# A change to a kernel

A Trainium2 kernel in raw Bass. Each change is traced through the code before it is run; then its result is given, and at the end why.

## The kernel

This version passes the check below. Parts that the changes do not touch are left out, as marked.

~~~python
from contextlib import ExitStack, contextmanager
# ... lines 2 to 7 stand in the diff
AX = mybir.AxisListType
P = 128
BIG = 1.0e30
PART = 2
PARTS = 4
PITCH = 136
ROW = 68
def program(nc, x_in, src, dst, attr, etype, eweight, W1, b1, W2, b2, U1, c1, U2, c2, gW, gb, bn_g, bn_b,
            ln_g, ln_b, rel, qkv_w, qkv_b, out_w, out_b, out):
    N, D = x_in.shape
    E, A = attr.shape
    NREL = rel.shape[0]
    WN = 125
    NW = N // WN
    EJ = E // WN
    HEADS = 8
    HD = D // HEADS
    PER_TURN = PART * PARTS
    T = -(-((E + NW * (P - 1)) // P) // PER_TURN) * PER_TURN
    TURNS = T // PER_TURN
    NQ = T // PART
# ... lines 29 to 32 left out
    tables = [nc.dram_tensor(f"table{i}", (N, D), F32, kind="Internal").ap() for i in range(7)]
    tab_p, tab_h, tab_x0, tab_x1, tab_x2, tab_k, tab_v = tables
    by_window = lambda ap: ap.rearrange("(w p) d -> p w d", p=WN)
    by_lane = lambda ap: ap.rearrange("(l t) c -> l t c", l=P)
    outer = ExitStack()
    def keep(name, shape, dt=F32):
        return outer.enter_context(nc.sbuf_tensor(name, shape, dt))
    @contextmanager
    def stage(title):
        snap = nc.snapshot_sems()
        ctx = ExitStack()
        with ctx:
            def sb(name, shape, dt=F32):
                return ctx.enter_context(nc.sbuf_tensor(f"{title}_{name}", shape, dt))
            yield sb, lambda name: nc.alloc_semaphore(f"{title}_{name}")
# ... lines 48 to 65 stand in the diff
        def __call__(self, ins):
            self.n += 1
            ins.then_inc(self.sem, 1)
            self.eng.wait_ge(self.sem, self.n)
    with outer:
        PS = outer.enter_context(nc.psum_tensor("PS", [P, 8 * 512], F32))
        def bank(b, parts, cols, at=0):
# ... lines 73 to 76 left out
        H = keep("H", [WN, NW, D])
        acc = keep("acc", [WN, 2, NW * PITCH])
        accw = [acc[:, k, :].rearrange("p (w c) -> p w c", c=PITCH) for k in range(2)]
# ... lines 80 to 85 stand in the diff
        dmeta = keep("dmeta", [P, T + PER_TURN, 4])
        smeta = keep("smeta", [P, T + PER_TURN, 4])
        tmeta = keep("tmeta", [P, T + PER_TURN, 2])
# ... lines 89 to 94 left out
        W1b = keep("W1b", [A, D])
        W2s = keep("W2s", [D, D])
        U1a = keep("U1a", [D, D])
# ... lines 98 to 104 stand in the diff
        c1col = keep("c1col", [D, 1])
        vecs = keep("vecs", [WN, 6, D])
# ... lines 107 to 112 stand in the diff
            lower = sb("lower", [P, P])
# ... lines 114 to 120 stand in the diff
            ki = sb("ki", [WN, EJ], I32)
            place = sb("place", [WN, 2, EJ], I32)
# ... lines 123 to 127 left out
            meta = sb("meta", [WN, EJ, 8])
# ... lines 129 to 135 left out
            loaded, zero_ready, zeroed = sem("loaded"), sem("zero_ready"), sem("zeroed")
            const_made, consts = sem("const_made"), sem("consts")
            weights_in, turned, turned_out = sem("weights_in"), sem("turned"), sem("turned_out")
# ... lines 139 to 143 left out
            staged, staged_seen = sem("staged"), sem("staged_seen")
            smeta_in = sem("smeta_in")
# ... lines 146 to 151 stand in the diff
                    sp.wait_ge(zero_ready, 1)
                    z = zeros[:, :].unsqueeze(1).broadcast_to([P, TURNS, PER_TURN * ROW])
                    sp.dma_start(dst_rows.rearrange("(l g t) c -> l g (t c)", l=P, t=PER_TURN), z).then_inc(zeroed, 16)
                    z = zeros[:, 0:PER_TURN * 4].unsqueeze(1).broadcast_to([P, TURNS, PER_TURN * 4])
# ... lines 156 to 166 stand in the diff
                    sp.wait_ge(wins, 2)
                    for i in range(2):
                        sp.dma_start(win_tab[i].rearrange("(p q) -> p q", q=4), wvali[:, i, :]).then_inc(wins_out, 16)
                    sp.wait_ge(wins_out, 32)
                    for i, o in enumerate((off_d, off_s)):
                        sp.dma_start(o[:, :], win_tab[i:i + 1, :]).then_inc(wins_in, 16)
                    sp.wait_ge(wins_in, 32)
                    at = attr.rearrange("(p j) a -> p j a", p=WN)
# ... lines 175 to 188 left out
                def _(pool):
# ... lines 190 to 220 left out
                def _(act):
# ... lines 222 to 225 left out
                    def put(c):
                        for h, (lo, n) in enumerate(HALF):
# ... lines 228 to 232 left out
                            act.copy(placebuf[:, :, lo:lo + n], place[:, :, j]).then_inc(staged, 1)
                    put(0)
                    with act.Fori(1, CHUNKS) as c:
                        put(c)
# ... lines 237 to 243 stand in the diff
                    for k in range(2):
                        pe.wait_ge(counted, k + 1)
                        nc.tensor.matmul(bank(2 + k, WN, NW), lower[0:WN, 0:WN], small[:, 1, :], start=True, stop=True)
                        nc.tensor.matmul(bank(4 + k, P, NW), ones[0:WN, :], small[:, 1, :], start=True,
                                         stop=True).then_inc(summed, 1)
                @block.vector
# ... lines 250 to 255 stand in the diff
                        link(v.memset(m[:, T:T + PER_TURN, :], 0.0))
                    dve.wait_ge(const_made, 6)
# ... lines 258 to 260 left out
                    kv, hi, lo, fix, acc_place = (kf[:, i, :] for i in range(5))
                    for k in range(2):
# ... lines 263 to 281 left out
                        total = bank(4 + k, WN, NW)
# ... lines 283 to 300 left out
                        link(v.tensor_tensor(wcmp[:, :, :], tcum[0:TQ, :].unsqueeze(1).broadcast_to([TQ, 4, NW]),
                                             tcol[:, :].unsqueeze(2).broadcast_to([TQ, 4, NW]), ALU.is_le))
                        link(v.tensor_reduce(wval[:, :], wcmp[:, :, :], AX.X, ALU.add))
                        v.tensor_scalar(wvali[:, k, :], wval[:, :], float(NW - 1), float(PITCH), ALU.min,
# ... lines 305 to 312 stand in the diff
        def over_nodes(row):
            return row.unsqueeze(1).broadcast_to([WN, NW, D])
        mean, var, std, rstd = (stat[:, i, :] for i in range(4, 8))
        def normalise(dve, link, squared, rooted, n, src_, eps=1e-5):
# ... lines 317 to 322 left out
            v.tensor_scalar(var, var, 1.0 / D, eps, ALU.mult, ALU.add).then_inc(squared, 1)
# ... lines 324 to 328 left out
        def layernorm_relu(dve, link, squared, rooted, n):
            normalise(dve, link, squared, rooted, n, X[:, :, :])
# ... lines 331 to 337 stand in the diff
                spare = sb("spare", [WN, NW, D]) if width > D else None
                ready, squared, rooted, link_sem = sem("ready"), sem("squared"), sem("rooted"), sem("link")
                picked, turned, turned_out = sem("picked"), sem("turned"), sem("turned_out")
                mixed, finished, stored = sem("mixed"), sem("finished"), sem("stored")
                stride = 256 if width <= 256 else 512
                with nc.Block() as block:
                    @block.vector
                    def _(dve):
                        link = Chain(dve, link_sem)
                        prepare(dve, link, squared, rooted)
                        dve.sem_inc(ready, 1)
                        dve.sem_inc(finished, 1)
# ... lines 350 to 355 stand in the diff
                        act.wait_ge(ready, 1)
                        with act.Fori(0, NW // BATCH) as g:
                            act.wait_ge(turned, g + 1)
                            act.copy(st[:, :, :], source[:, bass.ds(g * BATCH, BATCH), :]).then_inc(picked, 1)
                            act.wait_ge(turned, g + 2)
                            act.wait_ge(mixed, g + 1)
                            act.copy(hT[:, :, :], banks(0, 256, BATCH, D, WN)).then_inc(turned_out, 1)
                    @block.tensor
                    def _(pe):
                        pe.sem_inc(turned, 1)
                        pe.sem_inc(mixed, 1)
                        with pe.Fori(0, NW // BATCH) as g:
                            pe.wait_ge(picked, g + 1)
                            for i in range(BATCH):
                                last = nc.tensor.transpose(bank(0, D, WN, i * 256), st[:, i, :], ident[0:WN, 0:WN])
# ... lines 371 to 373 left out
                            for i in range(BATCH):
                                o = bank(3, WN, width, i * stride)
                                last = nc.tensor.matmul(o, hT[:, i, :], weight, start=True, stop=bias is None)
                                if bias is not None:
                                    last = nc.tensor.matmul(o, ones[0:1, 0:WN], bias, start=False, stop=True)
                            last.then_inc(mixed, 1)
                    @block.sync
                    def _(sp):
                        sp.wait_ge(finished, NW // BATCH + 1)
                        n = 0
                        for o, a in store(spare):
                            sp.dma_start(o, a).then_inc(stored, 16)
                            n += 1
                        if n:
                            sp.wait_ge(stored, 16 * n)
        def edge_pass(kind, table, meta, off, name):
            with stage(name) as (sb, sem):
                MW = 2 if meta is tmeta else 4
                gbuf = sb("gbuf", [P, PARTS, PART, D])
                slot = sb("slot", [P, PARTS, PART], I32)
# ... lines 394 to 406 stand in the diff
                    rows_in = [sem(f"rows_in{p}") for p in range(PARTS)]
                    dl = lambda p: rows[:, p, :, A + 1]
                else:
                    dl = (lambda p: mslot[:, p, :, 2]) if kind == "rel" else (lambda p: mslot[:, p, :, 1])
# ... lines 411 to 423 stand in the diff
                def summed_at(p, cols):
# ... lines 425 to 430 stand in the diff
                    @block.gpsimd
                    def _(pool):
                        def gather(g, p):
                            pool.wait_ge(idx_ready, part(g, p) + 1)
                            pool.sem_inc(idx_seen, 1)
# ... lines 436 to 442 left out
                    def _(sp):
                        if kind == "mlp":
                            def fetch(g, p):
                                sp.wait_ge(released, part(g, p) + 1)
                                sp.dma_start(rows[:, p, :, :], by_src[:, tile(g, p), :]).then_inc(rows_in[p], 16)
                            pipeline(sp, [(0, fetch)])
                    @block.scalar
                    def _(act):
                        if kind != "gcn":
                            act.sem_inc(turned_out, 2)
                        act.sem_inc(made, 2)
# ... lines 454 to 481 stand in the diff
                        def save_sorted(g, p):
# ... lines 483 to 498 stand in the diff
                        if kind != "score":
                            pe.sem_inc(released, 4)
                        if kind == "rel":
                            pe.wait_ge(cleared, 1)
                        def turn(g, p):
                            q = part(g, p)
                            pe.wait_ge(turned_out, q + 1)
                            if kind == "mlp":
                                pe.wait_ge(rows_in[p], g * 16 + 16)
                                pe.sem_inc(pe_seen, 1)
                            else:
                                pe.wait_ge(s_ready, q + 1)
                            for k in range(PART):
# ... lines 512 to 527 stand in the diff
                            q = part(g, p)
                            if kind in ("score", "attend") and p == 0:
# ... lines 530 to 550 stand in the diff
                            pe.wait_ge(s_ready, q + 1)
                            pe.wait_ge(added, q * 2 + 2)
                            if kind == "gcn":
                                pe.wait_ge(landed[p], g * 32 + 32)
# ... lines 555 to 570 stand in the diff
                        if kind != "mlp":
                            v.tensor_copy(index[:, :], meta[:, :, 0]).then_inc(index_made, 1)
                        v.memset(hm[:, :, :, :], 1.0).then_inc(cleared, 1)
                        v.memset(acc[:, :, :], 0.0).then_inc(cleared, 1)
# ... lines 575 to 585 stand in the diff
                            if kind == "mlp":
# ... lines 587 to 603 stand in the diff
                            dve.wait_ge(turned, q + 1)
                            for k in range(PART):
                                last = v.tensor_scalar(below[:, p, k, :], turned_at(p, P)[:, k, :], mslot[:, p, k, 3:4], 0.0,
                                                       ALU.is_lt, ALU.add, accum_out=rank[:, p % 2, k:k + 1])
                            last.then_inc(rank_written, 1)
                            dve.wait_ge(rank_written, q + 1)
                            dve.wait_ge(mixed, q + 1)
                            v.tensor_tensor(lt[:, p % 2, :, :], iota[:, :].unsqueeze(1).broadcast_to([P, PART, P]),
                                            rank[:, p % 2, :].unsqueeze(2).broadcast_to([P, PART, P]),
                                            ALU.is_equal).then_inc(turned_out, 1)
                        def add_gathered(g, p):
# ... lines 615 to 618 left out
                            v.tensor_tensor(tmp[:, p % 2, :, :], mixed_at(p, P, D), gbuf[:, p, :, :], ALU.add).then_inc(used, 1)
                        def times_relation(g, p):
# ... lines 621 to 623 left out
                            dve.wait_ge(released, q + 3)
                            v.tensor_tensor(hm[:, p % 2, :, 0:D], mixed_at(p, P, D), gbuf[:, p, :, :], ALU.mult).then_inc(used, 1)
                        def score(g, p):
                            q = part(g, p)
# ... lines 628 to 634 stand in the diff
                                            AX.X, ALU.add).then_inc(released, 1)
                        def shift(g, p):
                            q = part(g, p)
                            dve.wait_ge(mixed, q + 3)
                            dve.wait_ge(made, q + 1)
                            v.tensor_tensor(dsc[:, p % 2, :, :], scores[:, tile(g, p), :], mixed_at(p, P, HEADS),
                                            ALU.subtract).then_inc(used, 1)
                        def weigh(g, p):
# ... lines 643 to 645 left out
                            for k in range(PART):
                                last = v.tensor_tensor(
# ... lines 648 to 652 left out
                        at = []
                        def add_up(g, p):
# ... lines 655 to 658 left out
                            dve.wait_ge(released, q + 5)
                            for k in range(PART):
                                dve.wait_ge(added, q * 2 + (k + 3))
                                a = acc[:, k, bass.ds(at[p * PART + k], WIDTH)]
                                v.tensor_tensor(a, summed_at(p, WIDTH)[:, k, :], a, ALU.add).then_inc(added, 1)
                        pipeline(dve, {"mlp": [(3, one_hot), (2, add_gathered), (0, add_up)],
# ... lines 665 to 671 stand in the diff
            G = PER_TURN
            R = G * HEADS
            assert ROUNDS * SLOTS == TURNS
            with stage("max") as (sb, sem):
# ... lines 676 to 683 left out
                cand = sb("cand", [WN, SLOTS, G, HEADS])
                picked, turned, dl_out, scanned, back = (sem("picked"), sem("turned"), sem("dl_out"), sem("scanned"),
                                                         sem("back"))
# ... lines 687 to 692 stand in the diff
                def rounds(eng, steps):
                    for ahead, f in steps:
                        for s in range(ahead):
# ... lines 696 to 704 left out
                with nc.Block() as block:
                    @block.scalar
                    def _(act):
                        def pick(g, p):
# ... lines 709 to 712 left out
                        def lanes(g, p):
# ... lines 714 to 722 left out
                    def _(pe):
                        def turn(g, p):
# ... lines 725 to 747 left out
                    def _(dve):
# ... lines 749 to 766 left out
                        def one_hot(g, p):
# ... lines 768 to 770 left out
                        def keep_best(g, p):
                            t = turn_of(g, p)
                            dve.load(regs, off_d[0:1, bass.ds(t * G, G)])
                            at = [dve.snap(r, min_val=0, max_val=(NW - 1) * PITCH) for r in regs]
# ... lines 775 to 778 left out
                            v.scalar_tensor_tensor(out=cand[:, p, :, :], in0=gap[:, p, :].unsqueeze(2).broadcast_to([WN, G, HEADS]),
                                                   scalar=BIG, in1=m[:, :, 0:HEADS], op0=ALU.mult, op1=ALU.add).then_inc(steps_done, 1)
                            dve.wait_ge(steps_done, t * 2 + 2)
                            for i in range(G):
                                dve.wait_ge(merged, t * G + (i + 1))
                                a = acc[:, i % 2, bass.ds(at[i] + D, HEADS)]
                                last = v.tensor_tensor(a, cand[:, p, i, :], a, ALU.max).then_inc(merged, 1)
                            dve.wait_ge(merged, t * G + (G + 2))
                            dve.sem_inc(kept, 1)
                        dve.sem_inc(merged, 2)
# ... lines 789 to 795 stand in the diff
                lambda g, rows, _: nc.vector.tensor_copy(aux[:, bass.ds(g * BATCH, BATCH), :], rows),
                lambda _: [(by_window(tab_p), aux[:, :, :])])
        edge_pass("mlp", tab_p, None, off_d, "layer0")
        with stage("update0") as (sb, sem):
# ... lines 800 to 808 left out
            with nc.Block() as block:
                @block.vector
                def _(dve):
# ... lines 812 to 825 left out
                def _(act):
# ... lines 827 to 837 left out
                def _(pe):
# ... lines 839 to 876 left out
        with stage("update1") as (sb, sem):
            link_sem, squared, rooted, summed = sem("link"), sem("squared"), sem("rooted"), sem("summed")
            elu_in, elu_out, col_in, stored, done = sem("elu_in"), sem("elu_out"), sem("col_in"), sem("stored"), sem("done")
            brow = sb("brow", [WN, 4, D])
            with nc.Block() as block:
# ... lines 882 to 922 left out
                def _(pe):
                    for k in range(2):
                        pe.wait_ge(col_in, k + 1)
                        for w in range(NW):
                            last = nc.tensor.matmul(bank(k, WN, D), ones[0:WN, 0:WN], H[:, w, :], start=(w == 0), stop=(w == NW - 1))
                        last.then_inc(summed, 1)
                @block.sync
                def _(sp):
# ... lines 931 to 933 left out
        def hop_end(title, last_hop, table_out):
            with stage(title) as (sb, sem):
                link_sem, squared, rooted, stored, done = sem("link"), sem("squared"), sem("rooted"), sem("stored"), sem("done")
                with nc.Block() as block:
                    @block.vector
                    def _(dve):
# ... lines 940 to 956 left out
                    def _(act):
                        root(act, squared, rooted, 1)
                    @block.sync
                    def _(sp):
                        if not last_hop:
                            sp.wait_ge(done, 1)
                            sp.dma_start(by_window(table_out), aux[:, :, :]).then_inc(stored, 16)
                            sp.wait_ge(stored, 16)
# ... lines 965 to 967 left out
        def split_qkv(g, rows, spare):
            w = bass.ds(g * BATCH, BATCH)
# ... lines 970 to 977 stand in the diff
        def last_rows(dve, link, squared, rooted):
            v = nc.vector
            link(v.tensor_tensor(aux[:, :, :], accw[0][:, :, 0:D], accw[1][:, :, 0:D], ALU.add))
# ... lines 981 to 1012 left out
~~~

## The check

Each version is built for the chip and then run in the instruction-level simulator with its race detector on. The run must end, and the outputs must be finite and agree with the reference within bounds. A version can fail by a data race, a semaphore race, a deadlock, NaN or inf, wrong values, a read of memory that it has not written, or a refusal by the build. The simulator fills memory that was never written with NaN and refuses most reads of bytes that still belong to an earlier tile. The race detector takes semaphore waits and drains, with what follows from them, as order. Queue order serves between TensorE's matmuls and transposes, except in the row-tile case below; on another engine it does not order a compute instruction's write after an earlier compute instruction's read, whatever the distance. It also counts as data races, when nothing orders them, two engines on one PSUM bank and 32-partition quadrant, reads included; two matmuls from different row tiles of one tiling mode into one bank and quadrant; and two Pool instructions in which different Q7 cores both read or both write the same 16 partitions, the cores being counted from each operand's start partition. A wait on an engine's compute instruction covers its earlier compute instructions. Most reads of SBUF or PSUM bytes last written under another tensor's name are refused, padding included.

## Change 1, to the kernel above

~~~diff
--- before.py
+++ after.py
@@ -2,6 +2,7 @@
 import concourse.bass as bass
 from concourse import mybir
 F32 = mybir.dt.float32
+BF16 = mybir.dt.bfloat16
 I32 = mybir.dt.int32
 ALU = mybir.AluOpType
 ACT = mybir.ActivationFunctionType
@@ -48,18 +49,30 @@
         nc.clear_and_free_semaphores(nc.allocated_since(snap))
         nc.all_engine_barrier()
     def pipeline(eng, steps):
-        for start in range(-PARTS, 0):
-            for ahead, f in steps:
-                if start + ahead >= 0:
-                    f(0, start + ahead)
-        with eng.Fori(0, TURNS - 1) as g:
+        furthest = max(ahead for ahead, _ in steps)
+        peeled = -(-furthest // PARTS)
+        def straight(parts):
+            for at in parts:
+                for ahead, f in steps:
+                    if 0 <= at + ahead < NQ:
+                        f((at + ahead) // PARTS, (at + ahead) % PARTS)
+        straight(range(-furthest, 0))
+        with eng.Fori(0, TURNS - peeled) as g:
             for p in range(PARTS):
                 for ahead, f in steps:
                     f(g + (p + ahead) // PARTS, (p + ahead) % PARTS)
-        for p in range(PARTS):
-            for ahead, f in steps:
-                if p + ahead < PARTS:
-                    f(TURNS - 1, p + ahead)
+        straight(range((TURNS - peeled) * PARTS, NQ))
+    def split_parts(link, x, out3, part_f, rest):
+        v = nc.vector
+        b = [slice(32 * i, 32 * i + 32) for i in range(3)]
+        link(v.tensor_copy(out3[:, :], x))
+        link(v.tensor_copy(part_f, out3[:, :]))
+        link(v.tensor_tensor(rest, x, part_f, ALU.subtract))
+        for i in (1, 2):
+            link(v.tensor_copy(out3[b[i], :], rest[b[i], :]))
+        link(v.tensor_copy(part_f[b[2], :], out3[b[2], :]))
+        link(v.tensor_tensor(rest[b[2], :], rest[b[2], :], part_f[b[2], :], ALU.subtract))
+        link(v.tensor_copy(out3[b[2], :], rest[b[2], :]))
     class Chain:
         def __init__(self, eng, sem):
             self.eng, self.sem, self.n = eng, sem, 0
@@ -80,6 +93,10 @@
         aux = keep("aux", [WN, NW, D])
         ident = keep("ident", [P, P])
         ones = keep("ones", [P, P])
+        ones_b = keep("ones_b", [P, P], BF16)
+        ident_b = keep("ident_b", [P, P], BF16)
+        ident128 = keep("ident128", [P, P], BF16)
+        lane_diag = keep("lane_diag", [P, P], BF16)
         lane = keep("lane", [P, 1])
         iota = keep("iota", [P, P])
         iota1 = keep("iota1", [P, P])
@@ -98,7 +115,7 @@
         U1b = keep("U1b", [D, D])
         U2s = keep("U2s", [D, D])
         gWs = keep("gWs", [D, D])
-        relS = keep("relS", [NREL, D])
+        relS = keep("relS", [96, D], BF16)
         qkvT = keep("qkvT", [D, 3 * D])
         outT = keep("outT", [D, D])
         rows1 = keep("rows1", [1, 3, D])
@@ -107,6 +124,8 @@
         qkvb = keep("qkvb", [1, 3 * D])
         with stage("places") as (sb, sem):
             raw = sb("raw", [P, 4, D])
+            relraw = sb("relraw", [96, D])
+            relpart = sb("relpart", [96, 2, D])
             keys = sb("keys", [WN, 3, EJ], I32)
             wts = sb("wts", [WN, EJ])
             zeros = sb("zeros", [P, PER_TURN * ROW])
@@ -114,7 +133,7 @@
             wcol = sb("wcol", [WN, NW])
             TQ = T // 4
             tcol = sb("tcol", [TQ, 4])
-            onehot = sb("onehot", [WN, NW, EJ], mybir.dt.bfloat16)
+            onehot = sb("onehot", [WN, NW, EJ], BF16)
             cum = sb("cum", [WN, NW * EJ])
             cumw = cum[:, :].rearrange("p (w j) -> p w j", j=EJ)
             kf = H[:, :, :].rearrange("p w d -> p (w d)")[:, 0:5 * EJ].rearrange("p (i j) -> p i j", i=5)
@@ -146,6 +165,7 @@
             with nc.Block() as block:
                 @block.sync
                 def _(sp):
+                    sp.wait_ge(zero_ready, 1)
                     for i, a in enumerate((dst, src, etype)):
                         sp.dma_start(keys[:, i, :], a.rearrange("(p j) -> p j", p=WN)).then_inc(loaded, 16)
                     sp.dma_start(wts[:, :], eweight.rearrange("(p j) -> p j", p=WN)).then_inc(loaded, 16)
@@ -156,11 +176,12 @@
                     sp.dma_start(src_rows.rearrange("(l g t) c -> l g (t c)", l=P, t=PER_TURN), z).then_inc(zeroed, 16)
                     plain = [(X[:, :, :], by_window(x_in)), (W1a[:, :], W1[0:D, :]), (W1b[:, :], W1[D:D + A, :]),
                              (W2s[:, :], W2), (U1a[:, :], U1[0:D, :]), (U1b[:, :], U1[D:2 * D, :]), (U2s[:, :], U2),
-                             (gWs[:, :], gW), (relS[:, :], rel), (raw[:, 3, :], out_w),
+                             (gWs[:, :], gW), (raw[:, 3, :], out_w),
                              (rows1[:, 0, :], b2.unsqueeze(0)), (rows1[:, 1, :], c2.unsqueeze(0)),
                              (rows1[:, 2, :], b1.unsqueeze(0)), (qkvb[:, :], qkv_b.unsqueeze(0)),
                              (c1col[:, :], c1.unsqueeze(1)),
                              (raw[:, 0:3, :], qkv_w.rearrange("(i p) d -> p i d", p=P))]
+                    plain += [(relraw[32 * i:32 * i + NREL, :], rel) for i in range(3)]
                     plain += [(vecs[:, i, :], a.partition_broadcast(WN)) for i, a in enumerate((gb, bn_g, bn_b, ln_g, ln_b, out_b))]
                     for o, a in plain:
                         sp.dma_start(o, a).then_inc(weights_in, 16)
@@ -237,7 +258,7 @@
                 @block.tensor
                 def _(pe):
                     pe.wait_ge(consts, 2)
-                    pe.wait_ge(weights_in, 16 * 22)
+                    pe.wait_ge(weights_in, 16 * 24)
                     for i in range(3):
                         nc.tensor.transpose(bank(0, P, D, i * D), raw[:, i, :], ident[:, :])
                     nc.tensor.transpose(bank(1, P, D), raw[:, 3, :], ident[:, :]).then_inc(turned, 1)
@@ -250,6 +271,7 @@
                 def _(dve):
                     link = Chain(dve, dve_link)
                     v = nc.vector
+                    v.memset(relraw[:, :], 0.0)
                     v.memset(zeros[:, :], 0.0).then_inc(zero_ready, 1)
                     link(v.memset(meta[:, :, :], 0.0))
                     for m in (dmeta, smeta, tmeta):
@@ -305,8 +327,18 @@
                                         ALU.mult).then_inc(wins, 1)
                     dve.wait_ge(wins, 2)
                     dve.sem_inc(placed, 1)
+                    dve.wait_ge(consts, 2)
+                    v.tensor_copy(ones_b[:, :], ones[:, :])
+                    v.tensor_copy(ident_b[:, :], ident[:, :])
+                    v.tensor_scalar(ident128[:, :], ident[:, :], float(P), None, ALU.mult)
+                    v.tensor_scalar(lane_diag[:, :], ident[:, :], lane[:, 0:1], None, ALU.mult)
+                    dve.wait_ge(weights_in, 16 * 24)
+                    hi_, rest = relpart[:, 0, :], relpart[:, 1, :]
+                    split_parts(link, relraw[:, :], relS, hi_, rest)
         QM = keep("QM", [WN, NW * PITCH])
         qmw = QM[:, :].rearrange("p (w c) -> p w c", c=PITCH)
+        QM3 = keep("QM3", [WN, 3, NW * PITCH], BF16)
+        qm3w = [QM3[:, i, :].rearrange("p (w c) -> p w c", c=PITCH) for i in range(3)]
         scores = keep("scores", [P, T, HEADS])
         def over_windows(col):
             return col.unsqueeze(2).broadcast_to([WN, NW, D])
@@ -331,7 +363,7 @@
             link(nc.vector.scalar_tensor_tensor(out=H[:, :, :], in0=aux[:, :, :], scalar=0.0, in1=over_windows(rstd),
                                                 op0=ALU.max, op1=ALU.mult))
         BATCH = 5
-        def product(title, source, weight, bias, width, prepare, prepare_root, finish, store):
+        def product(title, source, weight, bias, width, prepare, prepare_root, finish, store, at_end=None):
             with stage(title) as (sb, sem):
                 st = sb("st", [WN, BATCH, D])
                 hT = sb("hT", [D, BATCH, WN])
@@ -350,6 +382,9 @@
                         with dve.Fori(0, NW // BATCH) as g:
                             dve.wait_ge(mixed, g + 2)
                             finish(g, banks(3, stride, BATCH, WN, width), spare).then_inc(finished, 1)
+                        if at_end:
+                            dve.wait_ge(finished, NW // BATCH + 1)
+                            at_end(link)
                     @block.scalar
                     def _(act):
                         prepare_root(act, squared, rooted)
@@ -394,13 +429,14 @@
                 mslot = sb("mslot", [P, PARTS, PART, MW])
                 S = sb("S", [P, PARTS, PART, WN])
                 hm = sb("hm", [P, 2, PART, PITCH])
-                lt = sb("lt", [P, 2, PART, P])
+                lt = sb("lt", [P, 2, PART, P], BF16 if kind in ("rel", "score", "attend") else F32)
                 tmp = sb("tmp", [P, 2, PART, D])
                 idx_ready, idx_seen, released = sem("idx_ready"), sem("idx_seen"), sem("released")
                 landed = [sem(f"landed{p}") for p in range(PARTS)]
                 s_ready, turned, turned_out, mixed, used = (sem("s_ready"), sem("turned"), sem("turned_out"),
                                                             sem("mixed"), sem("used"))
                 msg_ready, added, made = sem("msg_ready"), sem("added"), sem("made")
+                meta_ready = sem("meta_ready")
                 index_made, cleared, pe_seen = sem("index_made"), sem("cleared"), sem("pe_seen")
                 if kind == "mlp":
                     rows = sb("rows", [P, PARTS, PART, ROW])
@@ -411,13 +447,16 @@
                 if kind == "gcn":
                     rank = sb("rank", [P, 2, PART])
                     rank_written = sem("rank_written")
+                    lanes = sb("lanes", [P, PARTS, PART], BF16)
                     below = sb("below", [P, PARTS, PART, P])
                 if kind == "rel":
-                    toh = sb("toh", [P, PARTS, PART, NREL])
+                    toh = sb("toh", [P, PARTS, PART, 3 * 32], BF16)
                 if kind in ("score", "attend"):
+                    Sb = sb("Sb", [P, PARTS, PART, WN], BF16)
                     product_done = sem("product_done")
                     dsc = sb("dsc", [P, 2, PART, HEADS])
                 WIDTH = {"mlp": D + 2, "gcn": D, "rel": D + 1, "attend": D + HEADS}.get(kind)
+                rows_free = {"gcn": released, "score": used, "mlp": used, "rel": used, "attend": msg_ready}[kind]
                 part = lambda g, p: g * PARTS + p
                 tile = lambda g, p: bass.ds(g * PER_TURN + p * PART, PART)
                 by_src = by_lane(dst_rows)
@@ -425,6 +464,8 @@
                     return PS[0:WN, (p % 2) * 512:(p % 2) * 512 + PART * 256].rearrange("n (k c) -> n k c", k=PART)[:, :, 0:cols]
                 def turned_at(p, parts, cols=P):
                     return PS[0:parts, (2 + p % 2) * 512:(2 + p % 2) * 512 + PART * 256].rearrange("n (k c) -> n k c", k=PART)[:, :, 0:cols]
+                def turned_b(p, parts, cols=P):
+                    return PS[0:parts, (2 + p % 2) * 512:(2 + p % 2) * 512 + P].bitcast(BF16).rearrange("n (k c) -> n k c", k=PART)[:, :, 0:cols]
                 def mixed_at(p, parts, cols):
                     return PS[0:parts, (4 + p % 2) * 512:(4 + p % 2) * 512 + PART * 256].rearrange("n (k c) -> n k c", k=PART)[:, :, 0:cols]
                 with nc.Block() as block:
@@ -454,28 +495,32 @@
                         if kind != "mlp":
                             act.wait_ge(index_made, 1)
                         def pick(g, p):
-                            act.wait_ge(released, part(g, p) + 1)
+                            act.wait_ge(rows_free, part(g, p) + 1)
                             if kind == "mlp":
                                 act.wait_ge(rows_in[p], g * 16 + 16)
                                 act.copy(slot[:, p, :], rows[:, p, :, A]).then_inc(idx_ready, 1)
                             else:
-                                act.copy(mslot[:, p, :, :], meta[:, tile(g, p), :])
                                 act.copy(slot[:, p, :], index[:, tile(g, p)]).then_inc(idx_ready, 1)
+                        def pick_meta(g, p):
+                            act.wait_ge(released, part(g, p) + 1)
+                            if kind == "gcn":
+                                act.copy(lanes[:, p, :], meta[:, tile(g, p), 1])
+                            act.copy(mslot[:, p, :, :], meta[:, tile(g, p), :]).then_inc(meta_ready, 1)
                         def evacuate(g, p):
                             q = part(g, p)
-                            parts, cols = {"mlp": (A, P), "rel": (NREL, P)}.get(kind, (WN, P))
+                            parts = {"mlp": A, "rel": 96}.get(kind, WN)
                             act.wait_ge(turned, q + 1)
                             act.wait_ge(mixed, q + 1)
-                            act.copy(lt[0:parts, p % 2, :, 0:cols], turned_at(p, parts, cols)).then_inc(turned_out, 1)
+                            act.copy(lt[0:parts, p % 2, :, :], turned_at(p, parts) if kind == "mlp" else turned_b(p, parts)).then_inc(turned_out, 1)
                         def relu(g, p):
                             q = part(g, p)
-                            act.wait_ge(used, q + 3)
+                            act.wait_ge(used, q + 5)
                             act.wait_ge(released, q + 3)
                             nc.scalar.activation(hm[:, p % 2, :, 0:D], tmp[:, p % 2, :, :], ACT.Relu)
                             act.copy(hm[:, p % 2, :, D], rows[:, p, :, A + 2]).then_inc(made, 1)
                         def exponent(g, p):
                             q = part(g, p)
-                            act.wait_ge(used, q + 3)
+                            act.wait_ge(used, q + 5)
                             act.wait_ge(released, q + 3)
                             nc.scalar.activation(hm[:, p % 2, :, D:D + HEADS], dsc[:, p % 2, :, :], ACT.Exp,
                                                  scale=float(HD) ** -0.5).then_inc(made, 1)
@@ -483,16 +528,14 @@
                             act.wait_ge(mixed, part(g, p) + 3)
                             act.copy(tmeta[:, tile(g, p), :], mixed_at(p, P, 2)).then_inc(used, 1)
                         if kind == "mlp":
-                            pipeline(act, [(4, pick), (3, evacuate), (2, relu)])
+                            pipeline(act, [(5, pick), (3, evacuate), (2, relu)])
                         elif kind == "gcn":
-                            act.sem_inc(used, 2)
-                            pipeline(act, [(4, pick), (1, save_sorted)])
-                        elif kind == "rel":
-                            pipeline(act, [(4, pick), (3, evacuate)])
-                        elif kind == "score":
-                            pipeline(act, [(4, pick), (3, evacuate)])
+                            act.sem_inc(used, 4)
+                            pipeline(act, [(4, pick), (4, pick_meta), (1, save_sorted)])
+                        elif kind in ("rel", "score"):
+                            pipeline(act, [(5, pick), (4, pick_meta), (3, evacuate)])
                         else:
-                            pipeline(act, [(4, pick), (3, evacuate), (2, exponent)])
+                            pipeline(act, [(5, pick), (4, pick_meta), (3, evacuate), (2, exponent)])
                     @block.tensor
                     def _(pe):
                         pe.sem_inc(mixed, 2)
@@ -512,16 +555,17 @@
                                 if kind == "mlp":
                                     last = nc.tensor.transpose(turned_at(p, A)[:, k, :], rows[:, p, k, 0:A], ident[:, :])
                                 elif kind == "rel":
-                                    last = nc.tensor.transpose(turned_at(p, NREL)[:, k, :], toh[:, p, k, :], ident[:, :])
+                                    last = nc.tensor.transpose(turned_b(p, 96)[:, k, :], toh[:, p, k, :], ident_b[:, :])
                                 else:
-                                    last = nc.tensor.transpose(turned_at(p, WN)[:, k, :], S[:, p, k, :], ident[:, :])
+                                    last = nc.tensor.transpose(turned_b(p, WN)[:, k, :], Sb[:, p, k, :], ident_b[:, :])
                             last.then_inc(turned, 1)
                         def spread_keys(g, p):
                             pe.wait_ge(turned_out, part(g, p) + 1)
-                            pe.wait_ge(idx_ready, part(g, p) + 1)
+                            pe.wait_ge(meta_ready, part(g, p) + 1)
                             for k in range(PART):
-                                last = nc.tensor.matmul(turned_at(p, P)[:, k, :], mslot[:, p, k, 3:4].broadcast_to([P, P]),
-                                                        ident[:, :], start=True, stop=True)
+                                o = turned_at(p, P)[:, k, :]
+                                nc.tensor.matmul(o, lanes[:, p, k:k + 1].broadcast_to([P, P]), ident128[:, :], start=True, stop=False)
+                                last = nc.tensor.matmul(o, ones_b[:, :], lane_diag[:, :], start=False, stop=True)
                             last.then_inc(turned, 1)
                         regs = [pe.alloc_register(f"{name}_pe_window{i}") for i in range(PER_TURN)]
                         def mix(g, p):
@@ -530,21 +574,20 @@
                                 pe.load(regs, off[0:1, bass.ds(g * PER_TURN, PER_TURN)])
                             at = [pe.snap(regs[p * PART + k], min_val=0, max_val=(NW - 1) * PITCH) for k in range(PART)] if kind in ("score", "attend") else None
                             pe.wait_ge(turned_out, q + 3)
-                            pe.wait_ge(used, q + 1)
+                            pe.wait_ge(used, q + 3)
                             for k in range(PART):
                                 lhs = lt[:, p % 2, k, :]
                                 if kind == "mlp":
                                     last = nc.tensor.matmul(mixed_at(p, P, D)[:, k, :], lhs[0:A, :], W1b[:, :], start=True, stop=True)
                                 elif kind == "rel":
-                                    last = nc.tensor.matmul(mixed_at(p, P, D)[:, k, :], lhs[0:NREL, :], relS[:, :], start=True, stop=True)
+                                    last = nc.tensor.matmul(mixed_at(p, P, D)[:, k, :], lhs[0:96, :], relS[:, :], start=True, stop=True)
                                 elif kind == "gcn":
                                     last = nc.tensor.matmul(mixed_at(p, P, 2)[:, k, :], lhs, mslot[:, p, k, 0:2], start=True, stop=True)
-                                elif kind == "score":
-                                    last = nc.tensor.matmul(mixed_at(p, P, D)[:, k, :], lhs[0:WN, :],
-                                                            QM[:, bass.ds(at[k], D)], start=True, stop=True)
                                 else:
-                                    last = nc.tensor.matmul(mixed_at(p, P, HEADS)[:, k, :], lhs[0:WN, :],
-                                                            QM[:, bass.ds(at[k] + D, HEADS)], start=True, stop=True)
+                                    cols, skip = (D, 0) if kind == "score" else (HEADS, D)
+                                    for i in range(3):
+                                        last = nc.tensor.matmul(mixed_at(p, P, cols)[:, k, :], lhs[0:WN, :],
+                                                                QM3[:, i, bass.ds(at[k] + skip, cols)], start=(i == 0), stop=(i == 2))
                             last.then_inc(mixed, 1)
                         def total(g, p):
                             q = part(g, p)
@@ -555,16 +598,16 @@
                             elif kind == "mlp":
                                 pe.wait_ge(made, q + 3)
                             elif kind == "rel":
-                                pe.wait_ge(used, q + 3)
+                                pe.wait_ge(used, q + 5)
                             else:
-                                pe.wait_ge(msg_ready, q + 1)
+                                pe.wait_ge(msg_ready, q + 5)
                             for k in range(PART):
                                 rhs = gbuf[:, p, k, :] if kind == "gcn" else hm[:, p % 2, k, 0:WIDTH]
                                 last = nc.tensor.matmul(summed_at(p, WIDTH)[:, k, :], S[:, p, k, :], rhs, start=True, stop=True)
                             last.then_inc(released, 1)
                         pipeline(pe, {"mlp": [(3, turn), (2, mix), (1, total)], "rel": [(3, turn), (2, mix), (1, total)],
                                       "gcn": [(3, spread_keys), (1, mix), (1, total)], "score": [(3, turn), (2, mix)],
-                                      "attend": [(3, turn), (2, mix), (1, total)]}[kind])
+                                      "attend": [(3, turn), (2, mix), (0, total)]}[kind])
                     @block.vector
                     def _(dve):
                         v = nc.vector
@@ -575,11 +618,13 @@
                         dve.wait_ge(cleared, 2)
                         dve.sem_inc(added, 4)
                         if kind != "gcn":
-                            dve.sem_inc(used, 2)
+                            dve.sem_inc(used, 4)
                         if kind == "gcn":
                             dve.sem_inc(turned_out, 2)
                         if kind == "score":
                             dve.sem_inc(released, 4)
+                        if kind == "attend":
+                            dve.sem_inc(msg_ready, 4)
                         def one_hot(g, p):
                             q = part(g, p)
                             dve.wait_ge(released, q + 1)
@@ -587,17 +632,20 @@
                                 dve.wait_ge(rows_in[p], g * 16 + 16)
                                 v.tensor_copy(dmeta[:, tile(g, p), :], rows[:, p, :, A:ROW])
                             else:
-                                dve.wait_ge(idx_ready, q + 1)
+                                dve.wait_ge(meta_ready, q + 1)
                             if kind == "gcn":
                                 for k in range(PART):
                                     last = v.tensor_scalar(S[:, p, k, :], iota1[:, 0:WN], mslot[:, p, k, 1:2],
                                                            mslot[:, p, k, 2:3], ALU.is_equal, ALU.mult)
                             else:
-                                last = v.tensor_tensor(S[:, p, :, :], iota1[:, 0:WN].unsqueeze(1).broadcast_to([P, PART, WN]),
+                                last = v.tensor_tensor((Sb if kind == "score" else S)[:, p, :, :], iota1[:, 0:WN].unsqueeze(1).broadcast_to([P, PART, WN]),
                                                        dl(p).unsqueeze(2).broadcast_to([P, PART, WN]), ALU.is_equal)
+                            if kind == "attend":
+                                last = v.tensor_copy(Sb[:, p, :, :], S[:, p, :, :])
                             if kind == "rel":
-                                last = v.tensor_tensor(toh[:, p, :, :], iota[:, 0:NREL].unsqueeze(1).broadcast_to([P, PART, NREL]),
-                                                       mslot[:, p, :, 1].unsqueeze(2).broadcast_to([P, PART, NREL]), ALU.is_equal)
+                                last = v.tensor_tensor(toh[:, p, :, :].rearrange("e k (c r) -> e k c r", c=3),
+                                                       iota[:, 0:32].unsqueeze(1).unsqueeze(1).broadcast_to([P, PART, 3, 32]),
+                                                       mslot[:, p, :, 1:2].unsqueeze(2).broadcast_to([P, PART, 3, 32]), ALU.is_equal)
                             last.then_inc(s_ready, 1)
                         def sort_tile(g, p):
                             q = part(g, p)
@@ -628,7 +676,7 @@
                             dve.wait_ge(mixed, q + 3)
                             dve.wait_ge(landed[p], g * 32 + 32)
                             v.tensor_tensor(tmp[:, p % 2, :, :], mixed_at(p, P, D), gbuf[:, p, :, :], ALU.mult).then_inc(used, 1)
-                            dve.wait_ge(used, q + 3)
+                            dve.wait_ge(used, q + 5)
                             dve.sem_inc(product_done, 1)
                             v.tensor_reduce(scores[:, tile(g, p), :],
                                             tmp[:, p % 2, :, :].rearrange("e k (h d) -> e k h d", h=HEADS),
@@ -665,7 +713,7 @@
                                        "gcn": [(3, one_hot), (2, sort_tile), (0, add_up)],
                                        "rel": [(3, one_hot), (2, times_relation), (0, add_up)],
                                        "score": [(3, one_hot), (1, score)],
-                                       "attend": [(3, one_hot), (2, shift), (2, weigh), (0, add_up)]}[kind])
+                                       "attend": [(3, one_hot), (2, shift), (0, add_up), (1, weigh)]}[kind])
         def greatest_scores():
             SLOTS = 5
             ROUNDS = TURNS // SLOTS
@@ -687,6 +735,7 @@
                 back_out, s_ready, spread, kept, link_sem = (sem("back_out"), sem("s_ready"), sem("spread"), sem("kept"),
                                                              sem("link"))
                 steps_done, cleared, merged, pe_seen = sem("steps_done"), sem("cleared"), sem("merged"), sem("pe_seen")
+                link2 = sem("link2")
                 turn_of = lambda g, p: g * SLOTS + p
                 turned_at = lambda p, at: bank(p % 3, R, P, at)
                 spread_at = lambda p: bank(4 + p % 3, WN, G * (HEADS + 1))
@@ -789,7 +838,9 @@
                         dve.sem_inc(scanned, 2)
                         rounds(dve, [(2, scan), (2, one_hot), (0, keep_best)])
                         dve.wait_ge(merged, T + 2)
-                        v.tensor_tensor(qmw[:, :, D:D + HEADS], accw[0][:, :, D:D + HEADS], accw[1][:, :, D:D + HEADS], ALU.max)
+                        link = Chain(dve, link2)
+                        link(v.tensor_tensor(qmw[:, :, D:D + HEADS], accw[0][:, :, D:D + HEADS], accw[1][:, :, D:D + HEADS], ALU.max))
+                        split_columns(link, D, D + HEADS, aux[:, :, 0:HEADS])
         def first_norm(dve, link, squared, rooted):
             layernorm_relu(dve, link, squared, rooted, 1)
         product("rows0", H, W1a[:, :], rows1[:, 2, :], D, first_norm, lambda act, s, r: root(act, s, r, 1),
@@ -970,8 +1021,18 @@
             nc.vector.tensor_copy(qmw[:, w, 0:D], rows[:, :, 0:D])
             nc.vector.tensor_copy(aux[:, w, :], rows[:, :, D:2 * D])
             return nc.vector.tensor_copy(spare[:, w, :], rows[:, :, 2 * D:3 * D])
+        def split_columns(link, lo, hi, rest):
+            v = nc.vector
+            q = qmw[:, :, lo:hi]
+            link(v.tensor_copy(qm3w[0][:, :, lo:hi], q))
+            link(v.tensor_tensor(rest, q, qm3w[0][:, :, lo:hi], ALU.subtract))
+            link(v.tensor_copy(qm3w[1][:, :, lo:hi], rest))
+            link(v.tensor_tensor(rest, rest, qm3w[1][:, :, lo:hi], ALU.subtract))
+            v.tensor_copy(qm3w[2][:, :, lo:hi], rest)
+        X3 = H[:, :, :]
         product("qkv", H, qkvT[:, :], qkvb[:, :], 3 * D, first_norm, lambda act, s, r: root(act, s, r, 1), split_qkv,
-                lambda spare: [(by_window(tab_k), aux[:, :, :]), (by_window(tab_v), spare[:, :, :])])
+                lambda spare: [(by_window(tab_k), aux[:, :, :]), (by_window(tab_v), spare[:, :, :])],
+                lambda link: split_columns(link, 0, D, X3))
         edge_pass("score", tab_k, tmeta, off_d, "scores")
         greatest_scores()
         edge_pass("attend", tab_v, tmeta, off_d, "attend")
~~~

### Trace

**Step 1. The hunks, in order.**
- `BF16` is defined.
- `pipeline` gets `furthest`, `peeled` and `straight`; `split_parts` is new.
- New kept tensors are `ones_b`, `ident_b`, `ident128` and `lane_diag`. `relS` becomes `[96, D]` bf16.
- The "places" stage gains `relraw` and `relpart`, an earlier `zero_ready` wait on SP, `weights_in` at 24, and a DVE tail that makes the constants.
- `QM3` is added, and `product` takes `at_end`.
- `edge_pass` gets bf16 `lt`, `toh`, `Sb` and `lanes`, the semaphore `meta_ready`, and the choice `rows_free`.
- `turned_b` is a bf16 view of banks 2 and 3.
- `pick` is split from `pick_meta`. `used` starts at 4, and so does `msg_ready` in attend.
- `mix` runs three matmuls over `QM3`. Attend moves `total` to 0 and `weigh` to 1.
- `greatest_scores` and "qkv" end in `split_columns`.

**Step 2. Does `pipeline` cover each part once?** With `furthest` 5, `peeled` is 2. The prologue takes `at` from -5 to -1, so step 5 gives parts 0 to 4. The loop covers `at` from 0 to 4(TURNS-2)-1, and the tail runs to NQ-1 under `0 <= at + ahead < NQ`. With `furthest` 0 (SP's `fetch`), the loop runs all TURNS and both straight ranges are empty. Coverage is exact.

**Step 3. The "places" stage.** `plain` had 16 entries and 6 vectors, which is 22. It is now 15 + 3 + 6 = 24, matching both waits. `relraw` is cleared just before the memset that increments `zero_ready`, and SP now waits for that before its first DMA, so the rows above NREL hold zeros. DVE raises `zero_ready` first, so this wait cannot hang.

`split_parts` wraps every step in `link`, and its pairs `rest[b[2], :]` and `part_f[b[2], :]` both start at partition 64, in one quadrant. Rows 0-31 keep the high part, 32-63 the middle, and 64-95 the low. NREL is not printed; up to 32 fits.

**Step 4. bf16 transposes.** `turned_b` takes 128 fp32 columns, bitcast to 256 bf16, as two runs of 128. The Trainium skill's PSUM page says that a 2-byte transpose writes pairs of slots as one word, and is right where runs are even and 4-byte aligned; 128 at offsets 0 and 256 bytes satisfies that. Input, identity and output are all bf16. `toh` is 96 = 3*32 wide, and `relS` has 96 rows.

**Step 5. The three-matmul groups.** In `mix`, slice k=0 runs start, middle, stop before k=1 starts in the same bank. `first_mm` for k=1 clears the bits only after k=0 has finished accumulating. `spread_keys` follows the same sequence. It yields 128*dl + lane, with exact bf16 factors. The lines that build column 3 of the metadata are left out. Padding with dl 0 has spread key lane < 128, below any real key if dl starts at 1, as `iota1` suggests.

**Step 6. Can `gbuf[p]` be overwritten early, now that `pick` waits on `rows_free`?** For rel, score and mlp, `used` is 4 + done. `pick(q)` waits q+1, so the reader of part q-4 has finished. At q=5 the wait is 6: 4 plus parts 0 and 1. In attend, `msg_ready` at q+1 covers `weigh(q-4)`. Those are the readers of `gbuf`, and each consumer waits for `landed`, so the index read from `slot` is over as well. `mslot` and `lanes` stay behind `released`. Their readers precede `total(q-4)`, or in score the reduce of part q-4.

**Step 7. Deadlock in attend, the tightest case.** At step a, ACT starts with `pick(a+5)`, which waits for `msg_ready` = a+6, meaning `weigh(a+1)`. On DVE that comes after `one_hot(a+3)` (needs `pick_meta(a+3)`, ACT step a-1), `shift(a+2)` (needs `mix(a+2)`, and `exponent(a)` from step a-2) and `add_up(a)` (needs `total(a)`). On PE, `mix(a+2)` needs `evacuate(a+2)`, ACT step a-1. `total(a)` needs `msg_ready` a+5, which is `weigh(a)` from DVE step a-1. All lie earlier, so the chain advances; hidden waits in `weigh` cannot be checked. For mlp, `pick(a+5)` needs the fetch freed by `total(a+1)`, whose `relu(a+1)` ran at ACT step a-1; that also advances.

**Step 8. New neighbours on DVE in `one_hot`.** For attend the code issues
`last = v.tensor_tensor((Sb if kind == "score" else S)[:, p, :, :], ...)`
and at once
`last = v.tensor_copy(Sb[:, p, :, :], S[:, p, :, :])`.
Only the final `last` carries `then_inc(s_ready, 1)`. Is anything between them that orders the read of `S[:, p]` after its write? With q=0, p=0, the waits are `released` ≥ 1 and `meta_ready` ≥ 1, both before the `tensor_tensor`. After it come no semaphore, drain or other DVE instruction. The Trainium skill's VectorE page says that the pipeline drain does not make a same-engine read-after-write safe, and that a `tensor_copy` of the tail of a tile just written reads stale columns. Between two compute instructions of one engine, queue order is accepted by the check only on TensorE, the row-tile case apart. Elsewhere this code guards the same shape: `rank` is followed by `dve.wait_ge(rank_written, q + 1)`, and `score` waits on `used` before the reduce. The pair is therefore unordered on every attend part, first in the prologue at `at = -3`.

**Step 9. Remaining places.** `split_columns` links each dependent pair; only its last copy is bare, at block end. `at_end` waits for `finished` = NW//BATCH+1, so all `qmw` writes have landed, and the ACT reads of `H` are over before `X3` overwrites it. `score` writes `Sb` directly and has no such pair. Rel writes `S` and `toh` from separate inputs. The constants made after `consts` ≥ 2 do not read each other. The SBUF total cannot be formed, since N is not printed.

**Step 10. Weighing.** Build, semaphores, counts and values close on the printed lines. The certain fault is the unguarded write of `S` and read of `S` on the Vector engine in attend's `one_hot`. The forecast is a data race, reported in the attend pass, after earlier passes run cleanly.

Verdict before the run: it fails with a data race (chance of passing: 8 in 100).

### Result

The version failed with a data race.

~~~text
RaceCondition: Single-core race (core 0)
READ(attend_S) without proper synchronization with prior op WRITE(attend_S) which is DVE instruction #7697, but this READ is only synchronized with DVE instructions through #7696.
Prior Instruction I-8518 : DVE TensorTensor wait:S[attend_meta_ready]>=1 out=[dt.float32@attend_S_set:[[1000, 128], [1, 250]]] in=[dt.float32@iota1_set:[[128, 128], [0, 2], [1, 125]], dt.float32@attend_mslot_set+1:[[16, 128], [2, 2], [0, 125]]] op=AluOpType.is_equal 
Current Instruction I-8519 : DVE TensorCopy out=[dt.bfloat16@attend_Sb_set:[[1000, 128], [1, 250]]] in=[dt.float32@attend_S_set:[[1000, 128], [1, 250]]]  update:S[attend_s_ready]++1
~~~

## Trying a fix

Step 8 found this fault. `I-8519`, the copy into `attend_Sb`, reads `attend_S`, while its order with DVE reaches only #7696; `I-8518` is #7697. A repair needs a wait or an explicit drain between them, or an `Sb` that never reads `S`. The latter needs no new count.

~~~diff
--- before.py
+++ after.py
@@ -642,5 +642,6 @@
                                                        dl(p).unsqueeze(2).broadcast_to([P, PART, WN]), ALU.is_equal)
                             if kind == "attend":
-                                last = v.tensor_copy(Sb[:, p, :, :], S[:, p, :, :])
+                                last = v.tensor_tensor(Sb[:, p, :, :], iota1[:, 0:WN].unsqueeze(1).broadcast_to([P, PART, WN]),
+                                                       dl(p).unsqueeze(2).broadcast_to([P, PART, WN]), ALU.is_equal)
                             if kind == "rel":
                                 last = v.tensor_tensor(toh[:, p, :, :].rearrange("e k (c r) -> e k c r", c=3),
~~~

Both comparisons now read only `iota1` and `mslot`, and write different tensors, so the pair has no dependence left. `s_ready` stays on the later one and covers the earlier, and `released` still guards reuse of `S`, `Sb` and `mslot`. The bf16 comparison is the form that score already ran. No count or space changes. What remains is a fault hidden later in attend, such as in the left-out waits of `weigh`, or a value out of bounds; both look unlikely. Chance of passing: 87 in 100.

The patched version passed the check.

The run confirms that the `S`-to-`Sb` dependence was the only fault the check found, and no later one appeared in attend; the patched version was not run on a chip. The patch cures the fault by removing the read, with no wait added. It keeps the bf16 `Sb`, the moved `total` and `weigh`, and every count, and gives up only the copy itself. The printed lines show no second place to mend.

## Why change 1 failed

The deciding rule is the check's: outside TensorE, queue order does not order a read after a write on the same engine. The VectorE page of the Trainium skill agrees. Before the change there was no copy into `Sb`: TensorE read `S` behind `s_ready`, so no Vector instruction in `one_hot` read it.

On trn2 the page measured stale data when a `tensor_copy` read the tail of a tile just written. Here the copy reads the whole tile from its beginning, and whether the tail would be stale was not tried on a chip. The hazard is of the stated kind, but actual harm is unclear.

The trace in hindsight. The forecast before the first run was right, by the true cause: step 8 found the pair.

Recounted against the code: 15 + 3 + 6 = 24 loads; the wait of 6 on `used` at q=5 is 4 plus two parts; `weigh(a)` gives `msg_ready` a+5.

Steps 5, 6, 7 and 9 leaned on left-out lines: where dl starts, the `landed` waits of `add_gathered`, `times_relation` and `weigh`, the other waits inside `weigh`, and the unprinted N.

The patched version keeps the bf16 transposes, the `QM3` groups, the new `pipeline`, the buffer release rules and attend's order of `total` and `weigh`. Its pass bears out the conclusions of steps 2 to 7, step 7's no-deadlock argument included, for the sizes that the check ran.

To carry over. When a change adds a Vector instruction that reads what an earlier Vector instruction wrote, look between the two for a wait on an increment of the writer, or of a Vector compute instruction after it (directly, or through another engine that waited for it), or for an explicit drain; a single increment on the reader does not order them.
